# A change to a kernel

A Trainium2 kernel in raw Bass. Each change is traced through the code before it is run; then its result is given, and at the end why.

## The inputs

From the reference program:

~~~python
kernel_name = 'mk_adaln_ffn_d4_seqx_r8_fb1cd3'
~~~

The reference program's inputs, by name, type and shape:

~~~text
x: float32 [4, 256, 256]
fside_BxSxS_0: float32 [4, 256, 256]
cond_512: float32 [4, 64]
L0_cond_w: float32 [256]
L0_cond_u: float32 [256]
L0_ffn_w_gate: float32 [1024, 256]
L0_ffn_w_up: float32 [1024, 256]
L0_ffn_w_down: float32 [256, 1024]
L1_cond_w: float32 [256]
L1_cond_u: float32 [256]
L1_ffn_rw1: float32 [256, 128]
L1_ffn_rw2: float32 [128, 8]
L1_ffn_w1: float32 [8, 256, 1024]
L1_ffn_b1: float32 [8, 1024]
L1_ffn_w2: float32 [8, 1024, 256]
L1_ffn_b2: float32 [8, 256]
L2_cond_w: float32 [256]
L2_cond_u: float32 [256]
L2_ffn_wq_gate: int32 [704, 256]
L2_ffn_s_gate: float32 [704]
L2_ffn_wq_up: int32 [704, 256]
L2_ffn_s_up: float32 [704]
L2_ffn_wq_down: int32 [256, 704]
L2_ffn_s_down: float32 [256]
L3_cond_w: float32 [256]
L3_cond_u: float32 [256]
L3_ffn_ln_w: float32 [256]
L3_ffn_ln_b: float32 [256]
L3_ffn_W1: float32 [1024, 256]
L3_ffn_b1: float32 [1024]
L3_ffn_W2: float32 [256, 1024]
L3_ffn_b2: float32 [256]
~~~

## The kernel

This version passes the check below. Parts that the changes do not touch are left out, as marked.

~~~python
from contextlib import ExitStack
import concourse.bass as bass
from concourse import mybir
P = 128
ALU = mybir.AluOpType
ACT = mybir.ActivationFunctionType
F32 = mybir.dt.float32
F32R = mybir.dt.float32r
BF16 = mybir.dt.bfloat16
I32 = mybir.dt.int32
I16 = mybir.dt.int16
U32 = mybir.dt.uint32
AX = mybir.AxisListType
MAGIC = 1.5 * 2.0 ** 23
def bass_adaln_ffn_stack(nc: bass.Bass, A, out: bass.AP):
    B, S, C = A["x_bsc"].shape[0], 256, 256
    NT = B * S
    T = NT // P
    KC = C // P
# ... lines 20 to 22 left out
    E = A["moe_w1"].shape[0]
# ... lines 24 to 27 left out
    H3 = 1024
    HC3 = H3 // P
    NB = C // 32
    RING = 3
    TILES = (2 * NT + E) // P + E
    with ExitStack() as ctx:
# ... lines 34 to 53 left out
        big = sb("big", [P, 16384])
# ... lines 55 to 60 left out
        identb = sb("identb", [P, P], BF16)
        pick = sb("pick", [P, P], BF16)
        onesf = sb("onesf", [P, P])
        magic = sb("magic", [P, 2])
        w3T = sb("w3T", [P, 2, KC * H3], BF16)
        ps = [ctx.enter_context(nc.psum_tensor(f"bank{i}", [P, 512], F32)) for i in range(8)]
        wgu = big[:, 0:4096].rearrange("p (m k h) -> p m k h", m=2, k=KC)
        wd = big[:, 4096:6144].rearrange("p (c n) -> p c n", c=HC0)
        wgu_t = big[:, 6144:8192].bitcast(BF16).rearrange("p (m k h) -> p m k h", m=2, k=KC)
        wd_t = big[:, 8192:9216].bitcast(BF16).rearrange("p (c n) -> p c n", c=HC0)
        z = big[:, 9216:13312].rearrange("p (t h) -> p t h", t=4)
        q0T = big[:, 13312:14336].bitcast(BF16).rearrange("p (k t) -> p k t", k=KC)
        q2T = [big[:, w:w + 512].bitcast(BF16).rearrange("p (c t) -> p c t", c=HC0) for w in (14336, 14848)]
# ... lines 74 to 76 left out
        dc = [w3T[:, k].bitcast(F32) for k in range(2)]
        r0 = [big[:, 13312:14336], big[:, 14336:15360], yT[:, 0], yT[:, 0]]
        swept = [(df, db, nf, nb), (yT[:, 0], yT[:, 1], big[:, 11264:12288], big[:, 12288:13312])]
        swept += [swept[0], swept[0]]
        gv0 = [gv, big[:, 15360:16384], gv, gv]
        decay0 = [decay, big[:, 9216:9216 + NT + 1], decay, decay]
        silu0 = big[:, 15360:16384].rearrange("p (b n) -> p b n", b=2)
        W2_AT = KC * HI
        EW = W2_AT + IC * C
        hT = [yT[:, k].rearrange("p (c t) -> p c t", c=IC) for k in range(2)]
        W1_AT = RING * EW + NT
        b1r = big[0:E, W1_AT:W1_AT + HI]
        b1s = big[:, W1_AT + W2_AT:W1_AT + W2_AT + IC * TILES].rearrange("p (c j) -> p c j", c=IC)
        w1c = [w3T[:].rearrange("p m n -> p (m n)").bitcast(F32), big[:, W1_AT:W1_AT + W2_AT], y1[:].rearrange("p t c -> p (t c)")]
        gcT = big[0:2 * E, RING * EW:RING * EW + NT]
        yr = [y1[:], g[:, 0].rearrange("p k (a c) -> p (k a) c", c=C)]
# ... lines 93 to 98 left out
        br = scr[:, 6656:7296].bitcast(BF16)
        G = T // 2
        h2T = [big[:, 1536 * j:1536 * (j + 1)].rearrange("p (c t) -> p c t", c=HC2) for j in range(2)]
        silu2 = [big[:, 13824 + 512 * j:14336 + 512 * j] for j in range(3)]
        y3 = [big[:, 3840 + 512 * j:4352 + 512 * j] for j in range(2)]
        res = big[:, 4864:5888].bitcast(BF16).rearrange("p (t c) -> p t c", t=T)
        xh = big[:, 5888:6400].rearrange("p (t c) -> p t c", t=2)
        hb = big[:, 6400:6656].bitcast(BF16).rearrange("p (t c) -> p t c", t=2)
        hq = [big[:, 6656 + 256 * j:6912 + 256 * j].bitcast(BF16).rearrange("p (t c) -> p t c", t=2) for j in range(2)]
        hqT = [big[:, 7168 + 256 * j:7424 + 256 * j].bitcast(BF16).rearrange("p (k t) -> p k t", k=KC) for j in range(2)]
        a3 = [big[:, 7680 + 512 * j:8192 + 512 * j].bitcast(BF16) for j in range(2)]
        gl3 = [big[:, 8704 + 512 * j:9216 + 512 * j].bitcast(BF16) for j in range(2)]
        m3 = big[:, 9728:10752]
# ... lines 112 to 117 stand in the diff
        w3q = v[:].rearrange("p k t -> p (k t)").bitcast(BF16).rearrange("p (m n) -> p m n", m=2)
        r3t = g[:, 1].rearrange("p k t -> p (k t)").rearrange("p (t c) -> p t c", t=T)
        ss = small[:, 0:8]
        amax = small[:, 8:16]
        r_ = small[:, 16:24]
# ... lines 123 to 130 left out
        cb = sb("cb", [2 * E, C])
        xg = sb("xg", [P, 3, C])
        ygT = sb("ygT", [P, 2, KC, P])
        nident = ygT[:, 0, 0]
        yo = sb("yo", [P, 2, C])
        squares0 = [xg[:, j // 2].bitcast(BF16)[:, (j % 2) * C:(j % 2 + 1) * C] for j in range(6)] + \
                   [yo[:, 0].bitcast(BF16)[:, j * C:(j + 1) * C] for j in range(2)]
        zeros = sb("zeros", [P, C])
        tri = sb("tri", [P, P])
        Y1 = nc.dram_tensor("token_rows", (1 + NT, C), F32, kind="Internal").ap()
        YT = nc.dram_tensor("choice_rows", (1 + 2 * NT + E, C), F32, kind="Internal").ap()
# ... lines 142 to 185 left out
        NAMES = """zeroed ld_sgu ld_v ld_small ld_w ld_w3 ld_cb y1_ready y1_tr cum_ready
# ... lines 187 to 192 left out
            down_ready x_l0 sig1 yT_ready rh_ready rh_gelu logits lg_shift lg_exp masks_ready             gate_ready gcT_tr gcT_ready ps1_ready ps2_ready bias_ready l1_done             w3q w3t w3_copy l2_int xt2_tr sig2 y2_ready y2h_ready y2T_ready gu2_ready silu2_ready h2_ready down2 x_l2             r3_tr r3_copy sig3 y3_ready var3 pow3 hq3 hq3_tr hq3T u3_ready a3_ready g3_ready q3_ready
            q3_tr q3T_ready d3_ready ob_ready x_done stored w3_copy2 r3_copy2 bias_added br_ready b1_ready ld_b1 b1_turned b1s_ready w1_ready y1_stored a_ready b_ready rows_ps rows_ready ek_free zero_row""".split()
# ... lines 195 to 197 left out
        ld_yr = [sem(f"ld_yr_{p}") for p in range(G)]
        block = ctx.enter_context(nc.Block())
        HP2 = HC2 // 2
        turns = ["x0"]
        for p in range(G):
            turns += [(p, c, m) for c in range(HP2) for m in range(2)]
            if p == 0:
                turns += ["x1", "x2"]
            elif p + 2 < G:
                turns += [f"x{p + 2}"]
        bias_banks = (3, 4, 5, 7)
        def bank_of(turn):
            return ps[turns.index(turn) % 3]
        def freed(turn):
            n = turns.index(turn) - 3
            if n < 0:
                return None
            last = turns[n]
            if isinstance(last, str):
                return "sig2", int(last[1]) + 1
            return ("h2_ready" if last[2] else "silu2_ready"), HP2 * last[0] + last[1] + 1
        def tile_cols(i):
            return slice(i * P, (i + 1) * P)
        def down_bank(i):
            return ps[4][:, 0:C] if i == T - 1 else ps[2][:, (i % 2) * C:(i % 2 + 1) * C]
# ... lines 223 to 226 left out
        def transpose_w3(pe, te):
            pe.wait_ge(s["w3q"], 2)
            for b in range(4):
                bank = ps[b][:].bitcast(BF16)
                for j in range(8):
                    if b < 2:
                        src = w3q[:, 0, j * C + b * P:j * C + (b + 1) * P]
                    else:
                        c, k = 4 * (b - 2) + j // 2, j % 2
                        src = w3q[:, 1, k * H3:(k + 1) * H3].rearrange("p (i r) -> p r i", r=HC3)[:, c]
                    ins = te.transpose(bank[:, j * P:(j + 1) * P], src, identb[:])
                ins.then_inc(s["w3t"], 1)
        @block.sync
        def _(sp):
            sp.dma_start(cond[:], A["cond"].unsqueeze(0).to_broadcast([P, B, A["cond"].shape[1]])).then_inc(s["ld_small"], 16)
# ... lines 242 to 251 left out
            sp.dma_start(cb[E:2 * E, :], A["moe_b2"]).then_inc(s["ld_b2"], 16)
            sp.dma_start(sgu, A["s_gu"]).then_inc(s["ld_sgu"], 16)
            sp.wait_ge(s["zeroed"], 1)
            sp.dma_start(Y1[0:1, :], zeros[0:1, :]).then_inc(s["zero_row"], 16)
            sp.wait_ge(s["x_l0"], T)
            sp.dma_start(b1r, A["moe_b1"]).then_inc(s["ld_b1"], 16)
            for e in range(E):
# ... lines 259 to 263 left out
                at = (e % RING) * EW
# ... lines 265 to 271 left out
            sp.dma_start(cb[0:E, :], YT[1 + 2 * NT:1 + 2 * NT + E, :]).then_inc(s["ld_cb"], 16)
            sp.wait_ge(s["ratio_ready"], 4)
            sp.wait_ge(s["ps1_ready"], 2 * TILES)
            for p in range(G):
                for k in range(2):
                    at = 1 + k * NT + 2 * p * P
                    sp.dma_start(yr[k][:, 2 * p:2 * p + 2], YT[at:at + 2 * P, :].rearrange("(t p) c -> p t c", p=P)).then_inc(ld_yr[p], 16)
            out_v = out.rearrange("b (s p) c -> p (b s) c", p=P)
            for i in range(T):
                sp.wait_ge(s["x_done"], i + 1)
# ... lines 282 to 284 left out
        def _(pool):
            gp = nc.gpsimd
            steps = [0]
            def link(ins):
                steps[0] += 1
                ins.then_inc(s["pool_step"], 1)
                pool.wait_ge(s["pool_step"], steps[0])
            gp.memset(zeros[:], 0.0).then_inc(s["zeroed"], 1)
# ... lines 293 to 321 left out
            gp.tensor_copy(identb[:], identf[:]).then_inc(s["consts"], 1)
# ... lines 323 to 335 left out
            def bias_term(n):
                if n == 0:
                    link(gp.memset(pick[:], 0.0))
                    for row in (0, 64, 96):
                        link(gp.memset(pick[row:row + 1, :], 1.0))
                    pool.wait_ge(s["ld_l3rows"], 16 * 5)
                    link(gp.tensor_copy(br, brf))
                elif n == 4:
                    gp.tensor_copy(br[96:P], brf[96:P]).then_inc(s["br_ready"], 1)
                    pool.wait_ge(s["br_ready"], 1)
                elif n == 2:
                    link(gp.tensor_copy(br[64:P], brf[64:P]))
                else:
                    part = slice(64, P) if n == 1 else slice(96, P)
                    link(gp.tensor_tensor(brf[part], brf[part], br[part], ALU.subtract))
            for j in range(TILES + 5):
# ... lines 352 to 356 left out
                if j == 5:
                    pool.wait_ge(s["rowo_ready"], 1)
                if j >= 6:
                    pool.wait_ge(yg_stored[(j - 6) % 2], 16 * ((j - 6) // 2 + 1))
                if j >= TILES:
# ... lines 362 to 368 stand in the diff
                                          in_=yo[:, (j - 5) % 2], in_offset=None).then_inc(yg_stored[(j - 5) % 2], 16)
            for p in range(G):
                power(p, s["var3"], p + 1, r_[:, 2 * p:2 * p + 2], ss[:, 2 * p:2 * p + 2], s["pow3"])
        @block.scalar
        def _(act):
            sc = nc.scalar
            steps = [0]
            def link(ins):
                steps[0] += 1
                ins.then_inc(s["act_step"], 1)
                act.wait_ge(s["act_step"], steps[0])
# ... lines 380 to 390 left out
            def decay_of(n):
                if n >= 2:
                    act.wait_ge(s["swept"], 4 if n == 2 else 12)
                sc.activation(decay0[n], template, ACT.Copy, scale=ew[:, n // KC, n % KC:n % KC + 1]).then_inc(s["decay_ready"], 1)
# ... lines 395 to 401 left out
            def ternary(m):
                src = wgu[:, m] if m < 2 else wd
                dst = wgu_t[:, m] if m < 2 else wd_t
                link(sc.activation(src, src, ACT.Identity, bias=magic[:, 0:1], scale=wscale[:, m:m + 1]))
                sc.activation(dst, src, ACT.Sign, bias=magic[:, 1:2]).then_inc(s["w_ternary"], 1)
# ... lines 407 to 409 left out
            for b in range(B):
                ins = sc.activation(decay[:, b * S + 1:(b + 1) * S], tf[:, 2, b:b + 1].to_broadcast([P, S - 1]), ACT.Copy,
# ... lines 412 to 430 left out
            for b in range(B):
                yb = y0t[:, 2 * b:2 * b + 2]
                sc.activation(yb, yb, ACT.Copy, scale=tf[:, 0, b:b + 1]).then_inc(s["sx_ready"], 1)
# ... lines 434 to 470 left out
            def evict(i):
                for h in range(2):
# ... lines 473 to 475 left out
                    sc.activation(q2T[i % 2][:, 4 * h:4 * h + 4], ps[h][:].rearrange("p (c t) -> p c t", c=4),
                                  ACT.Identity, bias=magic[:, 1:2]).then_inc(s["q2T_ready"], 1)
# ... lines 478 to 499 left out
            for i in range(T):
                act.wait_ge(s["x_l0"], i + 1)
                sc.activation(y1[:, i], x[:, i], ACT.Sigmoid).then_inc(s["sig1"], 1)
            for h in range(2):
                for k in range(KC):
                    act.wait_ge(s["y1_tr"], 2 * h + k + 1)
                    sc.activation(yT[:, k, h * 512:(h + 1) * 512], ps[4 + 2 * h + k][:], ACT.Copy).then_inc(s["yT_ready"], 1)
# ... lines 507 to 513 left out
            def copy_gcT(h):
                act.wait_ge(s["gcT_tr"], h + 1)
                sc.activation(gcT[:, h * 512:(h + 1) * 512], ps[6][0:2 * E, :], ACT.Copy).then_inc(s["gcT_ready"], 1)
            def copy_w1(j):
                at = act.value_load(table[0:1, j:j + 1], min_val=0, max_val=(RING - 1) * EW)
# ... lines 519 to 524 left out
                sc.activation(w1c[j % 3], big[:, bass.ds(at, W2_AT)], ACT.Copy).then_inc(s["w1_ready"], 1)
# ... lines 526 to 528 left out
            sc.activation(b1s, ps[5][:, 0:IC * TILES].rearrange("p (c j) -> p c j", c=IC), ACT.Copy).then_inc(s["b1s_ready"], 1)
            def copy_xT(j):
# ... lines 531 to 533 left out
                sc.activation(ygT[:, j % 2].rearrange("p k t -> p (k t)"), ps[0][:, 0:C], ACT.Copy).then_inc(s["xt_copy"], 1)
            def gelu_tile(j):
                if j >= 2:
                    act.wait_ge(s["ps2_ready"], j - 1)
                for c in range(IC):
                    if c % 4 == 0:
                        act.wait_ge(s["ps1_ready"], 2 * j + c // 4 + 1)
                    ins = sc.activation(hT[j % 2][:, c], ps[1 + 2 * (j % 2) + c // 4][:, (c % 4) * P:(c % 4 + 1) * P], ACT.Gelu,
                                        bias=b1s[:, c, j:j + 1])
                    if c % 4 == 3:
                        ins.then_inc(s["h1_ready"], 1)
            def store_yo(j):
# ... lines 546 to 548 left out
                sc.activation(yo[:, j % 2], ps[5 + 2 * (j % 2)][:, 0:C], ACT.Copy).then_inc(s["yo_ready"], 1)
# ... lines 550 to 553 left out
            def load_w3():
                act.wait_ge(s["ek_free"], 1)
                act.dma_start(w3nat[0].rearrange("p (c k) -> p c k", c=HC3),
                              A["w3a"].rearrange("(p c) k -> p c k", c=HC3)).then_inc(s["ld_w3"], 16)
# ... lines 558 to 563 left out
            def load_rows():
                act.wait_ge(s["ratio_ready"], 4)
                for dst, n in ((sdrow, "s_down"), (lnw, "ln_w"), (lnb, "ln_b"), (brf[:, 0:H3], "b3a"), (brf[:, H3:H3 + C], "b3b")):
                    act.dma_start(dst, A[n].unsqueeze(0).to_broadcast([P, A[n].shape[0]])).then_inc(s["ld_l3rows"], 16)
            for j in range(TILES):
                if j == 15:
                    load_w3()
                elif j == 17:
                    load_rows()
                elif j == 18:
                    load_l2()
                gelu_tile(j)
                if j == TILES - 1:
                    sc.preload_act_table(ACT.Sigmoid)
# ... lines 578 to 586 left out
            for b in range(2, 4):
                act.wait_ge(s["w3t"], b + 1)
                sc.activation(w3T[:, 1, (b - 2) * 1024:(b - 1) * 1024], ps[b][:].bitcast(BF16), ACT.Copy).then_inc(s["w3_copy2"], 1)
            for b in range(2, 4):
                act.wait_ge(s["r3_tr"], b + 1)
                sc.activation(r3t[:, 2 * b:2 * b + 2].rearrange("p t c -> p (t c)"), ps[4 + b][:], ACT.Copy).then_inc(s["r3_copy2"], 1)
            def sigmoid_l2(p):
                act.wait_ge(s["xt2_tr"], p + 1)
                sc.activation(yT[:, :, 256 * p:256 * (p + 1)], bank_of(f"x{p}")[:].rearrange("p (k t) -> p k t", k=KC),
                              ACT.Sigmoid).then_inc(s["sig2"], 1)
            def head_y2(p):
# ... lines 598 to 600 left out
                sc.activation(y2r[:, p % 2, 0], yT[:, :, 256 * p:256 * (p + 1)], ACT.Copy).then_inc(s["y2h_ready"], 1)
            def sigmoid_l3(p):
                act.wait_ge(s["x_l2"], p + 1)
                if p >= 2:
                    act.wait_ge(s["y3_ready"], p - 1)
                sc.activation(y3[p % 2], x[:, 2 * p:2 * p + 2].rearrange("p t c -> p (t c)"), ACT.Sigmoid).then_inc(s["sig3"], 1)
            def silu_l2(p, c):
# ... lines 608 to 611 left out
                for j in range(2):
                    ins = sc.activation(silu2[n % 3][:, 256 * j:256 * j + 256], bank_of((p, c, 0))[:, 256 * j:256 * j + 256], ACT.Silu,
                                        scale=sgu[:, 0, 2 * c + j:2 * c + j + 1])
                ins.then_inc(s["silu2_ready"], 1)
            def copy_hqT(p):
# ... lines 617 to 628 stand in the diff
                sc.activation(gl3[i % 2], a3[i % 2], ACT.Gelu_apprx_tanh).then_inc(s["g3_ready"], 1)
            def copy_q3T(i):
                act.wait_ge(s["q3_tr"], i + 1)
                if i >= 2:
# ... lines 633 to 643 stand in the diff
            sc.preload_act_table(ACT.Silu)
            for p in range(G + 2):
                if 1 <= p <= G:
# ... lines 647 to 652 stand in the diff
                    silu_l2(p, 0)
                if p >= 2:
                    copy_q3T(2 * p - 4)
                if p < G:
                    silu_l2(p, 1)
                if p >= 2:
                    copy_ob(2 * p - 4)
                if p >= 1 and p + 1 < G:
                    head_y2(p + 1)
                if p < G:
                    silu_l2(p, 2)
                if p == 0:
# ... lines 665 to 676 stand in the diff
        def _(dve):
            ve = nc.vector
            steps = [0]
            def link(ins):
                steps[0] += 1
                ins.then_inc(s["dve_step"], 1)
                dve.wait_ge(s["dve_step"], steps[0])
# ... lines 684 to 806 left out
            ve.tensor_scalar(ss, ss, 1.0 / C, 1e-6, ALU.mult, ALU.add).then_inc(s["stat_tok"], 1)
# ... lines 808 to 909 left out
            ve.tensor_tensor(lg, l_ps, rmax.unsqueeze(2).to_broadcast([P, T, E]), ALU.subtract).then_inc(s["lg_shift"], 1)
# ... lines 911 to 948 left out
            for k in range(2):
                c = slice(k * T, (k + 1) * T)
                ve.tensor_tensor(in_slot[:, c], iota_r[:].unsqueeze(1).to_broadcast([P, T, P]),
                                 slot_of[:, 1, c].unsqueeze(2).to_broadcast([P, T, P]), ALU.is_equal).then_inc(s["a_ready"], 1)
# ... lines 953 to 993 left out
            for m in range(2):
                w3v = w3nat[m].rearrange("p (n j) -> p n j", j=32)
                half = ex_w[m][:, 1].unsqueeze(2).to_broadcast([P, 64, 32])
# ... lines 997 to 1000 left out
                ve.tensor_tensor(w3q[:, m].rearrange("p (n j) -> p n j", j=32), w3v, half, ALU.subtract).then_inc(s["w3q"], 1)
# ... lines 1002 to 1009 left out
            ve.tensor_tensor(qd, qd, sdrow.unsqueeze(1).to_broadcast([P, HC2, C]), ALU.mult).then_inc(s["l2_int"], 1)
            for b in range(2):
                dve.wait_ge(s["w3t"], b + 1)
                ve.tensor_copy(w3T[:, 0, b * 1024:(b + 1) * 1024], ps[b][:].bitcast(BF16)).then_inc(s["w3_copy"], 1)
# ... lines 1014 to 1017 left out
            ve.tensor_copy(b1t.rearrange("p (r i) -> p r i", r=HC3),
                           br[:, 0:H3].rearrange("p (i r) -> p r i", r=HC3)).then_inc(s["b1_ready"], 1)
            def pair(w, p):
                return w[:, 2 * p:2 * p + 2].rearrange("p t c -> p (t c)")
            def combine(p):
                dve.wait_ge(s["bias_ready"], p + 1)
                ve.tensor_tensor(pair(x, p), pair(x, p), ps[bias_banks[p]][:], ALU.add).then_inc(s["bias_added"], 1)
                for i in (2 * p, 2 * p + 1):
                    dve.wait_ge(ld_yr[p], 32)
                    dve.wait_ge(s["bias_added"], p + 1)
                    link(ve.scalar_tensor_tensor(x[:, i], yr[0][:, i], top[:, 0, i:i + 1], x[:, i], ALU.mult, ALU.add))
                    ve.scalar_tensor_tensor(x[:, i], yr[1][:, i], top[:, 1, i:i + 1], x[:, i], ALU.mult, ALU.add).then_inc(s["l1_done"], 1)
# ... lines 1030 to 1047 left out
            def add_l2(p):
                dve.wait_ge(s["down2"], p + 1)
                dve.wait_ge(s["l1_done"], 2 * p + 2)
                ve.tensor_tensor(pair(x, p), pair(x, p), ps[3][:], ALU.add).then_inc(s["x_l2"], 1)
            def norm_stats(p):
# ... lines 1053 to 1055 left out
                ve.tensor_tensor(pair(res, p), y3[p % 2], pair(r3t, p), ALU.mult).then_inc(s["y3_ready"], 1)
# ... lines 1057 to 1064 left out
            def norm_apply(p):
                for t in range(2):
                    ins = ve.scalar_tensor_tensor(xh[:, t], res[:, 2 * p + t], mv3[:, 2 * p + t, 0:1], lnw, ALU.subtract, ALU.mult)
# ... lines 1068 to 1074 left out
            def norm_scales(p):
# ... lines 1076 to 1081 left out
                ve.tensor_scalar(hinverse.bitcast(I16), bits, -1.0 / 65536, 260.0 * 128, ALU.mult, ALU.add)
                link(ve.tensor_scalar(hunit.bitcast(I16), bits, 1.0 / 65536, -6.0 * 128, ALU.mult, ALU.add))
            def norm_quant(p):
                hb3 = hb.rearrange("p t (n j) -> p (t n) j", j=32)
                link(ve.tensor_tensor(hb3, hb3, hinverse.unsqueeze(2).to_broadcast([P, 16, 32]), ALU.mult))
                link(ve.tensor_scalar(hb.bitcast(I16), hb, 127.0, None, ALU.min))
                if p >= 2:
                    dve.wait_ge(s["hq3_tr"], p - 1)
                ve.tensor_tensor(hq[p % 2].rearrange("p t (n j) -> p (t n) j", j=32), hb3.bitcast(I16),
                                 hunit.unsqueeze(2).to_broadcast([P, 16, 32]), ALU.mult).then_inc(s["hq3"], 1)
                dve.wait_ge(s["hq3"], p + 1)
            unit = ex3[:, 1:3].rearrange("p m n -> p (m n)").bitcast(BF16)[:, 0:P]
            inverse = ex3[:, 1:3].rearrange("p m n -> p (m n)").bitcast(BF16)[:, P:2 * P]
            by_block = [P, 32, 4]
            def gelu_scales(i):
                dve.wait_ge(s["g3_ready"], i + 1)
                top3 = ex3[:, 0, 0:32]
                link(ve.tensor_reduce(top3, gl3[i % 2].rearrange("p (r n q) -> p n r q", r=HC3, q=4), AX.XY, ALU.max, apply_absolute_value=True))
                link(ve.tensor_scalar(top3.bitcast(I32), top3.bitcast(I32), 0x7F800000, None, ALU.bitwise_and))
                link(ve.tensor_scalar(top3, top3, 2.0 ** -120, None, ALU.max))
                bits = top3.bitcast(I32).unsqueeze(2).to_broadcast(by_block)
                ve.tensor_scalar(inverse.bitcast(I16).rearrange("p (n q) -> p n q", q=4), bits, -1.0 / 65536, 260.0 * 128, ALU.mult, ALU.add)
                link(ve.tensor_scalar(unit.bitcast(I16).rearrange("p (n q) -> p n q", q=4), bits, 1.0 / 65536, -6.0 * 128, ALU.mult, ALU.add))
            def gelu_quant(i):
                t = m3[:, 0:512].bitcast(BF16)
                t3 = t.rearrange("p (r i) -> p r i", r=HC3)
                g3 = gl3[i % 2].rearrange("p (r i) -> p r i", r=HC3)
                link(ve.tensor_tensor(t3, g3, inverse.unsqueeze(1).to_broadcast([P, HC3, P]), ALU.mult))
                link(ve.tensor_scalar(t.bitcast(I16), t, 127.0, None, ALU.min))
                if i >= 2:
                    dve.wait_ge(s["q3_tr"], i - 1)
# ... lines 1113 to 1140 stand in the diff
                    gate_l2(p, 1)
                if 1 <= p <= G:
                    norm_scales(p - 1)
                if p < G:
                    gate_l2(p, 2)
                if p >= 1 and p + 1 < G:
# ... lines 1147 to 1166 stand in the diff
        def _(pe):
            te = nc.tensor
            def add_up(bank, n, part, of_den, tiles):
                k = n % KC
                plus, minus = ((g[:, n // KC, k], ek[:, k]) if of_den else (gv0[n], ekv[:, k]))
# ... lines 1172 to 1174 left out
                elif part == 1:
# ... lines 1176 to 1178 left out
                src, unit = ((minus, nident), (plus, identf[:]), (fwd, identf[:]), (bwd, identf[:]))[part]
                for i in tiles:
                    at = i - tiles[0]
                    ins = te.matmul(ps[bank + at // 4][:, (at % 4) * P:(at % 4 + 1) * P], src[:, tile_cols(i)], unit,
                                    start=(part == 0 and at % 4 == 0), stop=(part == 3 and at % 4 == 3))
                if part == 3:
                    ins.then_inc(s["den_ps" if of_den else "num_ps"], 1)
            def add_all(bank, n, of_den, tiles=tuple(range(T))):
                for part in range(4):
                    add_up(bank, n, part, of_den, tiles)
# ... lines 1189 to 1192 left out
            te.matmul(ps[7][:, 0:3], onesf[:], wsum, start=True, stop=True).then_inc(s["wabs_sum"], 1)
# ... lines 1194 to 1201 left out
            def gate_up(i, h):
# ... lines 1203 to 1206 left out
                for m in range(2):
                    for k in range(KC):
                        ins = te.matmul(ps[6 + m - 2 * (n % 2)][:], q0T[:, k, tile_cols(i)],
                                        wgu_t[:, m, k, h * 512:(h + 1) * 512], start=(k == 0), stop=(k == KC - 1))
                ins.then_inc(s["gu_ready"], 1)
            def turn_y0(q):
                for i in (2 * q, 2 * q + 1):
                    pe.wait_ge(s["q_magic"], i + 1)
                    for k in range(KC):
                        ins = te.transpose(ps[4 + (q + 2) % 4][:, k * 256 + (i % 2) * P:k * 256 + (i % 2 + 1) * P],
                                           y0t[:, i, k * P:(k + 1) * P], identf[:])
                ins.then_inc(s["q_tr"], 1)
            def turn(i):
                pe.wait_ge(s["q2_magic"], i + 1)
                for h in range(2):
                    if i >= 1:
                        pe.wait_ge(s["q2T_ready"], 2 * i - 1 + h)
                    for c in range(4):
                        ins = te.transpose(ps[h][:, c * P:(c + 1) * P], z[:, i % 4, (4 * h + c) * P:(4 * h + c + 1) * P], identf[:])
                    ins.then_inc(s["q2_tr"], 1)
            def down(i):
                pe.wait_ge(s["q2T_ready"], 2 * i + 2)
                if i >= 2:
                    pe.wait_ge(s["x_l0"], 2 * (i // 2))
# ... lines 1231 to 1236 stand in the diff
            pe.wait_ge(s["w_ternary"], 3)
            gate_up(0, 0)
            turn_y0(2)
            turn_y0(3)
            gate_up(0, 1)
# ... lines 1242 to 1246 left out
            for p in range(1, T // 2):
# ... lines 1248 to 1254 left out
                elif p == 2:
# ... lines 1256 to 1279 left out
            def ratio_to_tokens(l, bank, dst_sem):
# ... lines 1281 to 1293 left out
            for h in range(2):
                pe.wait_ge(s["yT_ready"], 2 * h + 2)
                for k in range(KC):
                    ins = te.matmul(ps[h][:], rw1[:, k], yT[:, k, h * 512:(h + 1) * 512], start=(k == 0), stop=(k == KC - 1))
                ins.then_inc(s["rh_ready"], 1)
            for i in range(T):
                pe.wait_ge(s["rh_gelu"], i // 4 + 1)
                ins = te.matmul(ps[2][:, i * E:(i + 1) * E], hrT[:, tile_cols(i)], rw2[:], start=True, stop=True)
            ins.then_inc(s["logits"], 1)
            pe.wait_ge(s["masks_ready"], 1)
            te.matmul(ps[3][:, 0:T * E], tri[:], msum, start=True, stop=True)
            te.matmul(ps[3][:, T * E:2 * T * E], onesf[:], msum, start=True, stop=True)
            te.matmul(ps[7][:, 0:2 * T * E], onesf[:], small[:, 320:448], start=True, stop=True).then_inc(s["cum_ready"], 1)
            pe.wait_ge(s["b_ready"], 1)
            for n in range(2 * T):
                pe.wait_ge(s["a_ready"], n // T + 1)
                ins = te.matmul(ps[6][:, 0:2 * TILES], in_slot[:, n], holds[:, n].rearrange("p m j -> p (m j)"),
                                start=(n == 0), stop=(n == 2 * T - 1))
            ins.then_inc(s["rows_ps"], 1)
            def turn_gates(h):
# ... lines 1314 to 1318 left out
                for i in range(4):
                    ins = te.transpose(ps[6][0:2 * E, i * P:(i + 1) * P], gc[:, 4 * h + i].rearrange("p m e -> p (m e)"), identf[:])
                ins.then_inc(s["gcT_tr"], 1)
            def x_transpose(j):
# ... lines 1323 to 1325 left out
                for k in range(KC):
                    ins = te.transpose(ps[0][:, k * P:(k + 1) * P], xg[:, j % 3, k * P:(k + 1) * P], identf[:])
                ins.then_inc(s["xt_ready"], 1)
            def down_tile(j, at):
# ... lines 1330 to 1332 left out
                for c in range(IC):
                    ins = te.matmul(ps[5 + 2 * (j % 2)][:, 0:C], hT[j % 2][:, c], big[:, bass.ds(at + (W2_AT + c * C), C)],
                                    start=(c == 0), stop=(c == IC - 1))
                ins.then_inc(s["ps2_ready"], 1)
            pe.wait_ge(s["table_ready"], 1)
            pe.wait_ge(s["ld_b1"], 16)
# ... lines 1339 to 1345 stand in the diff
                pe.wait_ge(s["w1_ready"], j + 1)
                pe.wait_ge(s["xt_copy"], j + 1)
                if j >= 2:
                    pe.wait_ge(s["h1_ready"], 2 * (j - 1))
                for c in range(IC):
                    for k in range(KC):
                        ins = te.matmul(ps[1 + 2 * (j % 2) + c // 4][:, (c % 4) * P:(c % 4 + 1) * P],
# ... lines 1353 to 1361 left out
                before = at
            down_tile(TILES - 1, before)
            transpose_w3(pe, te)
            pe.wait_ge(s["ratio_ready"], 4)
            pe.wait_ge(s["yo_ready"], TILES)
            ratio_to_tokens(3, 4, s["r3_tr"])
            pe.wait_ge(s["w3_copy"], 2)
# ... lines 1369 to 1381 stand in the diff
                    of, count = freed(f"x{p}")
                    pe.wait_ge(s[of], count)
                for k in range(KC):
                    for t in range(2):
                        ins = te.transpose(bank_of(f"x{p}")[:, k * 256 + t * P:k * 256 + (t + 1) * P],
                                           x[:, 2 * p + t, k * P:(k + 1) * P], identf[:])
                ins.then_inc(s["xt2_tr"], 1)
            def gate_up_l2(p, c, m):
                if freed((p, c, m)):
                    of, count = freed((p, c, m))
                    pe.wait_ge(s[of], count)
                for part in range(2):
                    if c == 0 and m == 0:
                        pe.wait_ge(s["y2T_ready" if part else "y2h_ready"], p + 1)
                    for j in range(2):
                        for k in range(KC):
                            ins = te.matmul(bank_of((p, c, m))[:, j * 256:(j + 1) * 256], qgu[:, m, k, (2 * c + j) * P:(2 * c + j + 1) * P],
                                            y2r[:, p % 2, part, k], start=(part == 0 and j == 0 and k == 0),
                                            stop=(part == 1 and j == 1 and k == KC - 1))
                ins.then_inc(s["gu2_ready"], 1)
            def down_l2(p, t):
                pe.wait_ge(s["h2_ready"], HP2 * (p + 1))
                if p >= 1:
                    pe.wait_ge(s["x_l2"], p)
                for c in range(HC2):
                    ins = te.matmul(ps[3][:, t * C:(t + 1) * C], h2T[p % 2][:, c, t * P:(t + 1) * P], qd[:, c],
                                    start=(c == 0), stop=(c == HC2 - 1))
                if t:
                    ins.then_inc(s["down2"], 1)
            def norm_to_channels(p):
                pe.wait_ge(s["hq3"], p + 1)
                if p >= 1:
                    pe.wait_ge(s["q3T_ready"], 2 * p - 1)
                for k in range(KC):
                    for t in range(2):
                        ins = te.transpose(ps[6][:].bitcast(BF16)[:, k * 256 + t * P:k * 256 + (t + 1) * P],
                                           hq[p % 2][:, t, k * P:(k + 1) * P], identb[:])
                ins.then_inc(s["hq3_tr"], 1)
            def up_l3(i):
                pe.wait_ge(s["hq3T"], i // 2 + 1)
                for h in range(2):
                    if i >= 1:
                        pe.wait_ge(s["a3_ready"], 2 * i - 1 + h)
                    elif h == 0:
                        pe.wait_ge(s["b1_ready"], 1)
                    for k in range(KC):
                        te.matmul(ps[4 + h][:], hqT[i // 2 % 2][:, k, (i % 2) * P:(i % 2 + 1) * P],
                                  w3T[:, 0, k * H3 + h * 512:k * H3 + (h + 1) * 512], start=(k == 0), stop=False)
                    te.matmul(ps[4 + h][:], pick[:], b1t[:, h * 512:(h + 1) * 512], start=False, stop=True).then_inc(s["u3_ready"], 1)
            def turn_l3(i):
                pe.wait_ge(s["q3_ready"], i + 1)
                if i == 0 or i % 2 and i + 1 < T:
                    pe.wait_ge(s["hq3T"], (i + 3) // 2)
                else:
                    pe.wait_ge(s["q3T_ready"], i)
                for c in range(HC3):
                    ins = te.transpose(ps[6][:].bitcast(BF16)[:, c * P:(c + 1) * P], q3[i % 2][:, c * P:(c + 1) * P], identb[:])
                ins.then_inc(s["q3_tr"], 1)
            def down_l3(i):
                pe.wait_ge(s["q3T_ready"], i + 1)
                if i >= 1:
                    pe.wait_ge(s["ob_ready"], i)
                else:
                    pe.wait_ge(s["bias_added"], G)
# ... lines 1446 to 1453 stand in the diff
                if p < G:
                    gate_up_l2(p, 0, 0)
                    gate_up_l2(p, 0, 1)
                if p >= 2:
# ... lines 1458 to 1483 stand in the diff
    import concourse.bacc as bacc
    from concourse.bass_utils import run_bass_kernel_spmd as run
    a = {k: np.asarray(w) for k, w in inputs.items()}
    B, S, C = a["x"].shape
    def cols(w):
        return np.moveaxis(w.reshape(*w.shape[:-1], -1, 128), -1, 0)
    def pad_last(w, n):
        return np.concatenate([w, np.zeros((*w.shape[:-1], n - w.shape[-1]), w.dtype)], -1)
    hq = -(-a["L2_ffn_s_gate"].shape[0] // 128) * 128
    arrays = {
        "x_bsc": a["x"],
        "xT": a["x"].reshape(B * S, C).T,
        "kT": a["fside_BxSxS_0"].reshape(B * S, C).T,
# ... lines 1497 to 1521 left out
    A = {n[3:]: nc.dram_tensor(n, w.shape, mybir.dt.from_np(w.dtype), kind="ExternalInput").ap()
         for n, w in arrays.items()}
    out = nc.dram_tensor("out_x", (B, S, C), F32, kind="ExternalOutput").ap()
# ... lines 1525 to 1527 left out
~~~

## The check

Each version is built for the chip and then run in the instruction-level simulator with its race detector on. The run must end, and the outputs must be finite and agree with the reference within bounds. A version can fail by a data race, a semaphore race, a deadlock, NaN or inf, wrong values, a read of memory that it has not written, or a refusal by the build. The simulator fills memory that was never written with NaN and refuses most reads of bytes that still belong to an earlier tile.

## Change 1, to the kernel above

~~~diff
--- before.py
+++ after.py
@@ -112,6 +112,7 @@
         q3 = [big[:, 10752 + 512 * j:11264 + 512 * j].bitcast(BF16) for j in range(2)]
         q3T = [big[:, 11776 + 512 * j:12288 + 512 * j].bitcast(BF16).rearrange("p (c t) -> p c t", c=HC3) for j in range(2)]
         ob = [big[:, 12800 + 128 * j:12928 + 128 * j].bitcast(BF16) for j in range(2)]
+        ob_pair = big[:, 12800:13056].bitcast(BF16)
         ob2 = big[:, 13056:13184].bitcast(BF16)
         b1t = big[:, 13312:13824].bitcast(BF16)
         w3nat = [ek[:].rearrange("p k t -> p (k t)"), ekv[:].rearrange("p k t -> p (k t)")]
@@ -362,7 +363,9 @@
                     if j == TILES:
                         for b in range(3):
                             pool.wait_ge(ld_xg[b], 16 * (TILES // 3))
-                    bias_term(j - TILES)
+                        bias_term(0)
+                    if j < TILES + 4:
+                        bias_term(j - TILES + 1)
                 if j >= 5:
                     pool.wait_ge(s["yo_ready"], j - 4)
                     gp.indirect_dma_start(out=YT, out_offset=bass.IndirectOffsetOnAxis(ap=rowo[:, j - 5:j - 4], axis=0),
@@ -617,12 +620,13 @@
                 act.wait_ge(s["hq3_tr"], p + 1)
                 sc.activation(hqT[p % 2], ps[6][:].bitcast(BF16)[:, 0:512].rearrange("p (k t) -> p k t", k=KC),
                               ACT.Copy).then_inc(s["hq3T"], 1)
+            def copy_u3(i):
+                for h in range(2):
+                    act.wait_ge(s["u3_ready"], 2 * i + h + 1)
+                    if i >= 2:
+                        act.wait_ge(s["g3_ready"], i - 1)
+                    sc.activation(a3[i % 2][:, h * 512:(h + 1) * 512], ps[4 + h][:], ACT.Copy).then_inc(s["a3_ready"], 1)
             def gelu_l3(i):
-                for h in range(2):
-                    n = 2 * i + h
-                    act.wait_ge(s["u3_ready"], n + 1)
-                    ins = sc.activation(a3[i % 2][:, h * 512:(h + 1) * 512], ps[4 + h][:], ACT.Copy)
-                    ins.then_inc(s["a3_ready"], 1)
                 act.wait_ge(s["a3_ready"], 2 * i + 2)
                 if i >= 2:
                     act.wait_ge(s["q3_ready"], i - 1)
@@ -633,11 +637,17 @@
                     act.wait_ge(s["d3_ready"], i - 1)
                 sc.activation(q3T[i % 2], ps[6][:].bitcast(BF16).rearrange("p (c t) -> p c t", c=HC3),
                               ACT.Copy).then_inc(s["q3T_ready"], 1)
+            def copy_last(h):
+                act.wait_ge(s["q3_tr"], T + h)
+                act.wait_ge(s["d3_ready"], T - 2)
+                c = slice(4 * h, 4 * h + 4)
+                sc.activation(q3T[(T - 1) % 2][:, c], ps[6][:].bitcast(BF16).rearrange("p (c t) -> p c t", c=HC3)[:, c],
+                              ACT.Copy).then_inc(s["q3T_ready"], 1)
             def copy_ob(i):
                 act.wait_ge(s["d3_ready"], i + 1)
                 if i >= 2:
                     act.wait_ge(s["x_done"], i - 1)
-                sc.activation(ob[i % 2], ps[7][:, 0:C], ACT.Copy).then_inc(s["ob_ready"], 1)
+                sc.activation(ob[(i + 1) % 2], ps[7][:, 0:C], ACT.Copy).then_inc(s["ob_ready"], 1)
             act.wait_ge(s["ld_sgu"], 16)
             sigmoid_l2(0)
             head_y2(0)
@@ -647,6 +657,8 @@
                     sigmoid_l3(p - 1)
                 if p >= 1 and p + 1 < G:
                     sigmoid_l2(p + 1)
+                if 1 <= p < G:
+                    sc.preload_act_table(ACT.Silu)
                 if p >= 3:
                     copy_ob(2 * p - 5)
                 if p < G:
@@ -665,12 +677,23 @@
                     sigmoid_l2(1)
                     head_y2(1)
                 if 1 <= p <= G:
+                    sc.preload_act_table(ACT.Gelu_apprx_tanh)
+                if 2 <= p <= G:
+                    gelu_l3(2 * p - 3)
+                if 1 <= p <= G:
                     copy_hqT(p - 1)
-                    sc.preload_act_table(ACT.Gelu_apprx_tanh)
+                    copy_u3(2 * p - 2)
                     gelu_l3(2 * p - 2)
-                if p >= 2:
+                if 1 <= p < G:
+                    sc.preload_act_table(ACT.Sigmoid)
+                if p == G + 1:
+                    copy_last(0)
+                    copy_last(1)
+                elif p >= 2:
                     copy_q3T(2 * p - 3)
                 if 1 <= p <= G:
+                    copy_u3(2 * p - 1)
+                if p == G:
                     gelu_l3(2 * p - 1)
             copy_ob(T - 1)
         @block.vector
@@ -1113,28 +1136,41 @@
                 ve.tensor_tensor(q3[i % 2].rearrange("p (r i) -> p r i", r=HC3), t3.bitcast(I16),
                                  unit.unsqueeze(1).to_broadcast([P, HC3, P]), ALU.mult).then_inc(s["q3_ready"], 1)
                 dve.wait_ge(s["q3_ready"], i + 1)
+            def last_quant(h):
+                half = slice(4 * h, 4 * h + 4)
+                i = T - 1
+                t = m3[:, 0:512].bitcast(BF16)[:, 512 * h:512 * h + 512]
+                t3 = t.rearrange("p (r i) -> p r i", r=4)
+                link(ve.tensor_tensor(t3, gl3[i % 2].rearrange("p (r i) -> p r i", r=HC3)[:, half],
+                                      inverse.unsqueeze(1).to_broadcast([P, 4, P]), ALU.mult))
+                link(ve.tensor_scalar(t.bitcast(I16), t, 127.0, None, ALU.min))
+                dve.wait_ge(s["q3_tr"], i - 1)
+                ve.tensor_tensor(q3[i % 2].rearrange("p (r i) -> p r i", r=HC3)[:, half], t3.bitcast(I16),
+                                 unit.unsqueeze(1).to_broadcast([P, 4, P]), ALU.mult).then_inc(s["q3_ready"], 1)
+            def finish_pair(i):
+                dve.wait_ge(s["ob_ready"], i + 2)
+                at = slice(i, i + 2)
+                link(ve.tensor_tensor(ob_pair, ob_pair, res[:, at].rearrange("p t c -> p (t c)"), ALU.add))
+                ve.tensor_tensor(x[:, at].rearrange("p t c -> p (t c)"), x[:, at].rearrange("p t c -> p (t c)"), ob_pair,
+                                 ALU.add).then_inc(s["x_done"], 2)
+                dve.wait_ge(s["x_done"], i + 2)
             def finish_tile(i):
                 dve.wait_ge(s["ob_ready"], i + 1)
-                link(ve.tensor_tensor(ob2, ob[i % 2], res[:, i], ALU.add))
+                link(ve.tensor_tensor(ob2, ob[(i + 1) % 2], res[:, i], ALU.add))
                 ve.tensor_tensor(x[:, i], x[:, i], ob2, ALU.add).then_inc(s["x_done"], 1)
                 dve.wait_ge(s["x_done"], i + 1)
             dve.wait_ge(s["ld_sgu"], 16)
             combine(0)
             scale_y2(0)
             rest_y2(0)
+            combine(1)
             for p in range(G + 2):
-                if 1 <= p <= G:
-                    add_l2(p - 1)
-                if 3 <= p <= G:
-                    finish_tile(2 * p - 5)
                 if 1 <= p <= G:
                     norm_stats(p - 1)
                 if p >= 1 and p + 1 < G:
                     scale_y2(p + 1)
                 if p < G:
                     gate_l2(p, 0)
-                if p == 0:
-                    combine(1)
                 if 1 <= p <= G:
                     norm_apply(p - 1)
                 if p < G:
@@ -1147,20 +1183,28 @@
                     rest_y2(p + 1)
                 if 1 <= p <= G:
                     norm_quant(p - 1)
-                if 2 <= p <= G:
-                    finish_tile(2 * p - 4)
+                if 3 <= p <= G:
+                    finish_pair(2 * p - 5)
+                elif p == 2:
+                    finish_tile(0)
                 if p >= 2:
                     gelu_scales(2 * p - 3)
-                if p >= 2:
+                if p == G + 1:
+                    last_quant(0)
+                    last_quant(1)
+                elif p >= 2:
                     gelu_quant(2 * p - 3)
-                if 1 <= p <= G:
-                    gelu_scales(2 * p - 2)
-                    gelu_quant(2 * p - 2)
                 if p == 0:
                     scale_y2(1)
                     rest_y2(1)
                 if p + 2 < G:
                     combine(p + 2)
+                if 1 <= p <= G:
+                    gelu_scales(2 * p - 2)
+                if p < G:
+                    add_l2(p)
+                if 1 <= p <= G:
+                    gelu_quant(2 * p - 2)
             for i in range(T - 3, T):
                 finish_tile(i)
         @block.tensor
@@ -1231,6 +1275,9 @@
                 for c in range(HC0):
                     ins = te.matmul(down_bank(i), q2T[i % 2][:, c], wd_t[:, c], start=(c == 0), stop=(c == HC0 - 1))
                 ins.then_inc(s["down_ready"], 1)
+            def keep_clock(bank, n):
+                for _ in range(n):
+                    te.matmul(ps[bank][:], identb[:], zeros[:].bitcast(BF16), start=True, stop=True)
             low, high = (0, 1, 2, 3), (4, 5, 6, 7)
             turn_y0(0)
             turn_y0(1)
@@ -1339,7 +1386,9 @@
             for c in range(IC):
                 ins = te.matmul(ps[5][:, c * TILES:(c + 1) * TILES], b1r[:, c * P:(c + 1) * P], of_tile[0:E, :], start=True, stop=True)
             ins.then_inc(s["b1_turned"], 1)
+            keep_clock(3, 3)
             x_transpose(0)
+            keep_clock(3, 2)
             before = None
             for j in range(TILES):
                 at = pe.value_load(table[0:1, j:j + 1], min_val=0, max_val=(RING - 1) * EW)
@@ -1369,13 +1418,14 @@
             pe.wait_ge(s["w3_copy2"], 2)
             pe.wait_ge(s["r3_copy"], 2)
             pe.wait_ge(s["r3_copy2"], 2)
+            keep_clock(6, 8)
             pe.wait_ge(s["ld_b2"], 16)
             pe.wait_ge(s["ld_cb"], 16)
             pe.wait_ge(s["gcT_ready"], 2)
-            for i in range(T):
-                ins = te.matmul(ps[bias_banks[i // 2]][:, (i % 2) * C:(i % 2 + 1) * C], gcT[:, tile_cols(i)], cb[:], start=True, stop=True)
-                if i % 2:
-                    ins.then_inc(s["bias_ready"], 1)
+            def bias(p):
+                for i in (2 * p, 2 * p + 1):
+                    ins = te.matmul(ps[bias_banks[p]][:, (i % 2) * C:(i % 2 + 1) * C], gcT[:, tile_cols(i)], cb[:], start=True, stop=True)
+                ins.then_inc(s["bias_ready"], 1)
             def x_to_channels(p):
                 pe.wait_ge(s["l1_done"], 2 * p + 2)
                 if freed(f"x{p}"):
@@ -1446,8 +1496,24 @@
                 for c in range(HC3):
                     te.matmul(ps[7][:, 0:C], q3T[i % 2][:, c], w3T[:, 1, c * C:(c + 1) * C], start=(c == 0), stop=False)
                 te.matmul(ps[7][:, 0:C], pick[:], br[:, H3:H3 + C], start=False, stop=True).then_inc(s["d3_ready"], 1)
+            def turn_last(h):
+                pe.wait_ge(s["q3_ready"], T + h)
+                pe.wait_ge(s["q3T_ready"], T - 1)
+                for c in range(4 * h, 4 * h + 4):
+                    ins = te.transpose(ps[6][:].bitcast(BF16)[:, c * P:(c + 1) * P], q3[(T - 1) % 2][:, c * P:(c + 1) * P], identb[:])
+                ins.then_inc(s["q3_tr"], 1)
+            def down_last():
+                pe.wait_ge(s["ob_ready"], T - 1)
+                for c in range(HC3):
+                    if c % 4 == 0:
+                        pe.wait_ge(s["q3T_ready"], T + c // 4)
+                    te.matmul(ps[7][:, 0:C], q3T[(T - 1) % 2][:, c], w3T[:, 1, c * C:(c + 1) * C], start=(c == 0), stop=False)
+                te.matmul(ps[7][:, 0:C], pick[:], br[:, H3:H3 + C], start=False, stop=True).then_inc(s["d3_ready"], 1)
+            for p in range(G):
+                bias(p)
             x_to_channels(0)
             pe.wait_ge(s["l2_int"], 1)
+            keep_clock(6, 9)
             for p in range(G + 2):
                 if p >= 1 and p + 1 < G:
                     x_to_channels(p + 1)
@@ -1458,26 +1524,35 @@
                     turn_l3(2 * p - 4)
                 if p < G:
                     gate_up_l2(p, 1, 0)
+                    gate_up_l2(p, 1, 1)
+                if p >= G:
+                    keep_clock(0, 3)
                 if p >= 2:
                     down_l3(2 * p - 4)
                 if p < G:
-                    gate_up_l2(p, 1, 1)
                     gate_up_l2(p, 2, 0)
                     gate_up_l2(p, 2, 1)
-                if 1 <= p <= G:
-                    norm_to_channels(p - 1)
-                    up_l3(2 * p - 2)
                 if p == 0:
                     x_to_channels(1)
                 if p < G:
                     down_l2(p, 0)
-                if p >= 2:
+                if p == G:
+                    keep_clock(0, 16)
+                if 1 <= p <= G:
+                    norm_to_channels(p - 1)
+                    up_l3(2 * p - 2)
+                if p < G:
+                    down_l2(p, 1)
+                if p == G + 1:
+                    keep_clock(0, 8)
+                    turn_last(0)
+                    turn_last(1)
+                    down_last()
+                elif p >= 2:
                     turn_l3(2 * p - 3)
                 if 1 <= p <= G:
                     up_l3(2 * p - 1)
-                if p < G:
-                    down_l2(p, 1)
-                if p >= 2:
+                if 2 <= p <= G:
                     down_l3(2 * p - 3)
 def kernel(**inputs):
     import numpy as np
~~~

### Trace

1. The hunks, in order.
- `ob_pair`: words 12800:13056 of `big`, covering `ob[0]` then `ob[1]`.
- Pool: `bias_term(0..4)` move one trip earlier.
- ACT: `gelu_l3` splits into `copy_u3` and `gelu_l3`; new `copy_last` reads `ps[6]` by halves; `copy_ob` writes `ob[(i + 1) % 2]`.
- ACT loop: table preloads added, odd `gelu_l3` deferred one trip.
- DVE: `last_quant`, `finish_pair`, `finish_tile` slot swap; `combine(1)`, `add_l2` and the gelu steps move.
- PE: `keep_clock` writes banks 3, 6, 0; `bias(p)`; `turn_last` writes `ps[6]` by halves; `down_last`; loop reordered.

2. Sizes. `bias_banks` has 4 entries for `range(G)`, so G = 4, T = 8, NT = 1024. HC3 = 8. The loops run p = 0..5. `ps[6][:].bitcast(BF16)` is 1024 bf16 per partition, 2 KiB, the whole bank.

3. Pool. At j = TILES: `bias_term(0)`, then `bias_term(1)`; at TILES+1, +2, +3: terms 2, 3, 4. The order 0..4 is kept, each term is linked, and the `ld_xg` waits still come first. `br_ready` is incremented once.

4. `ob` slots. `copy_ob(i)` writes `ob[(i+1)%2]`. `finish_pair(i)` runs at p = 3, 4 with i = 1, 3. Tile 1 lands in `ob[0]`, tile 2 in `ob[1]`, matching `res[:, 1:3]` in `ob_pair` order; tiles 3 and 4 likewise. `finish_tile` covers 0 at p = 2 and 5, 6, 7 at the end. `x_done` runs 1, 3, 5, 6, 7, 8. `copy_ob(3)` waits `x_done >= 2`, met at 3; `copy_ob(4)` waits 3; `copy_ob(5)` waits 4, met at 5; `copy_ob(6)` waits 5; `copy_ob(7)` waits 6. Each wait lands on or after the finish that last read the slot. `finish_pair(1)` waits `ob_ready >= 3`, which covers both halves.

5. `a3`, `gl3`. `copy_u3(i)` waits `g3_ready >= i - 1`, the gelu of tile i-2, last reader of `a3[i % 2]`. ACT order is u3(0), g(0), u3(1) at p = 1; g(1), u3(2), g(2), u3(3) at p = 2; and g(5), u3(6), g(6), u3(7), g(7) at p = 4. Each gelu runs once, in tile order, so `g3_ready` keeps its meaning. `gelu_l3(7)` waits `q3_ready >= 6`, tile 5's quantisation, last reader of `gl3[1]`.

6. Is there a cycle among the queues? Trip p = 3 by hand. PE: `turn_l3(2)` needs `q3_ready` 3, from DVE's last step of p = 2. `down_l3(2)` needs `ob_ready` 2 from `copy_ob(1)`, early in ACT p = 3, which needs `d3_ready` 2 from PE p = 2. `norm_to_channels(2)` needs `hq3` 3 from DVE p = 3 `norm_quant(2)`, ahead of `finish_pair(1)`. That pair needs `copy_ob(2)`, which needs `down_l3(2)`, earlier on PE. `gelu_scales(3)` needs ACT `gelu_l3(3)`, issued before `copy_hqT(2)`. `turn_l3(3)` needs `q3_ready` 4 and `hq3T` 3, both now reachable. `add_l2(3)` needs `down_l2(3, 1)`, issued before `turn_l3(3)`. Trip p = 5: `copy_ob(5)` needs `x_done` 4, given by `finish_pair(3)` at DVE p = 4; `copy_ob(6)` needs 5, the same increment. `down_last` needs `ob_ready` 7 from `copy_ob(6)`, issued before `copy_last(0)`. No cycle appears in these trips. The waits inside `gate_l2`, `norm_stats` and `scale_y2` are left out.

7. `keep_clock` operands. `zeros` is [P, 256] fp32, 512 bf16 after the bitcast; the output is [128, 512] fp32, one bank; `identb` is bf16. The shapes are legal. `zeros` is written by the first Pool memset; the PE waits on constants are left out.

8. `keep_clock` banks.
- `keep_clock(6, 8)`: `ratio_to_tokens(3, 4, ...)` fills banks 4 to 7, whose copies are covered by `r3_copy >= 2` and `r3_copy2 >= 2` just above. The `copy_gcT` reads of `ps[6]` come earlier on ACT than the copies behind `r3_copy2`.
- `keep_clock(6, 9)`: `bias_banks` is (3, 4, 5, 7), so bank 6 is idle until `norm_to_channels(0)`.
- `keep_clock(0, ...)` at p = 4, 5: with chunks 0..2, `turns` has 28 entries; index 27, turn (3, 2, 1), is the last user of bank 0. It is freed by `h2_ready` 12, and `down_l2(3, 0)` waits `HP2 * 4` = 12 in p = 3, before any of these writes.
- `keep_clock(3, 3)` and `(3, 2)`: `ps[3]` last held the sums behind `cum_ready`; their DVE readers are left out. PE has waited on `b_ready` and `table_ready` by then.

9. `down_l2(p, 0)` writes `ps[3]` after `x_l2 >= p`; `add_l2(p-1)` now sits at the end of DVE trip p-1, and that wait orders it. For p = 0 the reader of `ps[3]` is `combine(0)`, covered through `l1_done >= 2` in `x_to_channels(0)`. `up_l3(0)` writes banks 4, 5 after `hq3` 1, which DVE raises at p = 1, after `combine(2)` at p = 0.

10. `last_quant`. `q3_ready` is 7 after tile 6, 8 after h = 0, 9 after h = 1. The halves of `t` are disjoint, bf16 columns 0:512 and 512:1024. `q3_tr >= 6` frees `q3[1]` from tile 5. Tiles 0..6 give `q3_tr` 7 and `q3T_ready` 7.

11. Does anything separate the two halves in bank 6? `turn_last(0)` waits `q3_ready >= 8`, `q3T_ready >= 7`, writes bf16 columns 0:512 of `ps[6]`, and raises `q3_tr` to 8. `copy_last(0)` waits `q3_tr >= 8` and `d3_ready >= 6`, reads those columns on all 128 partitions, and raises `q3T_ready` to 8. `turn_last(1)` waits `q3_ready >= 9` and `pe.wait_ge(s["q3T_ready"], T - 1)`, which is 7 again, already met, then writes columns 512:1024 of the same bank. The value 9 comes from DVE `last_quant(1)`, whose only outside wait is `q3_tr >= 6`; it does not depend on `copy_last(0)`. PE first waits for `q3T_ready >= 8` inside `down_last`, after both turns. So the ScalarE read of `ps[6]` and the TensorE write into it are unordered. The Trainium skill, "PSUM — Partial Sum Buffer", states that two engines on one bank and quadrant collide even at disjoint columns, with wrong reads, and that the guard goes by bank rather than address. This is a bank conflict.

12. The rest of the tail. `copy_last(1)` waits `q3_tr >= 9`. `down_last` reads `q3T[1]` chunks 0..3 after `q3T_ready` 8 and chunks 4..7 after 9, and writes `ps[7]` after `ob_ready` 7. `d3_ready >= 6` frees `q3T[1]` from tile 5; `d3_ready` ends at 8 for `copy_ob(7)`. These accesses are ordered.

13. Weighing. Steps 3 to 10 and 12 close on quoted waits, apart from the left-out lines noted in steps 6 to 8. Step 11 does not close: the missing order between `copy_last(0)` and `turn_last(1)` on bank 6 is a property of the waits and holds on every schedule. The bytes are disjoint, so the forecast rests on the bank rule. The expected first failure is a data race in the form of a PSUM bank conflict on `ps[6]` at the last tile.

Verdict before the run: it fails with a data race (chance of passing: 24 in 100).

### Result

The version failed with a data race.

~~~text
PsumBankConflict: PSUM bank conflict (core 0): Activation READ(bank6) and the earlier PE WRITE(bank6) both use PSUM bank 6, partitions 0-31, and nothing orders them: the earlier instruction is PE instruction #1707 and engine Activation is only synchronized with PE instructions through #1703.
Prior Instruction I-6536 :  PE Matmult out=[dt.bfloat16@bank6_set+896:[[1024, 128], [1, 128]]] in=[dt.bfloat16@identb_set:[[128, 128], [1, 128]], dt.bfloat16@big_set+23424:[[32768, 128], [1, 128]]] start_tensor_calc=True stop_tensor_calc=True is_transpose=True tile_size=(128, 128) tile_position=(0, 0)  update:S[q3_tr]++1
Current Instruction I-1973 : ACT Activation wait:S[d3_ready]>=6 out=[dt.bfloat16@big_set+24576:[[32768, 128], [1, 512]]] in=[dt.bfloat16@bank6_set:[[1024, 128], [1, 512]], 0, 1, 0] func=ActivationFunctionType.Copy  update:S[q3T_ready]++1
~~~

## Trying a fix

Step 11 found this fault. PE #1707 writes at offset 896, the c = 7 transpose of `turn_last(1)`; ACT's `bank6` read of 512 columns is `copy_last(0)`, synchronized only through #1703. The second turn must wait for that copy; q3T_ready 8 signals it.

~~~diff
--- before.py
+++ after.py
@@ -1499,5 +1499,5 @@
             def turn_last(h):
                 pe.wait_ge(s["q3_ready"], T + h)
-                pe.wait_ge(s["q3T_ready"], T - 1)
+                pe.wait_ge(s["q3T_ready"], T - 1 + h)
                 for c in range(4 * h, 4 * h + 4):
                     ins = te.transpose(ps[6][:].bitcast(BF16)[:, c * P:(c + 1) * P], q3[(T - 1) % 2][:, c * P:(c + 1) * P], identb[:])
~~~

`turn_last(0)` still waits for 7; `turn_last(1)` now waits for 8, the increment of `copy_last(0)`, which needs only `q3_tr` 8 and `d3_ready` 6, both raised earlier on PE. So the bank changes hands without a cycle, and `copy_last(1)` still follows `q3_tr` 9. `last_quant(1)` can still overlap the first copy. The remaining risk is a later fault in the final `down_last`, `copy_ob(7)` or `finish_tile` calls, whose printed waits appear complete. Chance of passing: 88 in 100.

The patched version passed the check.

The run confirms that the order between `copy_last(0)` and `turn_last(1)` was missing; the patched version was not run on a chip. The patch cures the fault. It gives up the second transposes' overlap with the first copy, though "must wait" is too strong: bank 0, idle here, would do. In "needs only `q3_tr` 8 and `d3_ready` 6", ACT's queue also puts `copy_ob(6)` first, needing `d3_ready` 7 and `x_done` 5.

## Why change 1 failed

The deciding rule is in the Trainium skill, "PSUM — Partial Sum Buffer": the accesses of two engines are to be kept apart by bank and quadrant, not by address. Before the change, `turn_l3` raised `q3_tr` only after all eight transposes, and `copy_q3T` waited for that.

By that page, when the two accesses meet in time on a chip, it raises `PSUM_COLLISION`, the run ends with status 1004, and the read may return wrong data (not run).

The trace in hindsight. Step 11 decided it and holds. Step 1 is false in two items: `bias_term(0)` stays at j = TILES, and only terms 1 to 4 move one trip earlier, as step 3 has it; and `gelu_l3(7)` is not deferred but stays at p = 4, as step 5 has it. In step 3, "each term is linked" is false of `bias_term(4)`, which is ordered by its own wait on `br_ready` instead. None of this bore on the result.

The result settles step 13's doubt: the checker flags disjoint columns of one bank. Steps 6, 7 and 8 rested partly on left-out lines. In step 8, HP2 = 3 was inferred from the calls, and the place of `copy_gcT` on ACT was assumed, its call sites being unprinted. The patched version leaves the `keep_clock` calls, the `ob` swap and the loop order alone and passes, so the simulator reports no fault there; no run tested any of them alone.

To carry over. When a PE write and its ScalarE evacuation are split into halves so that they overlap, check which PSUM bank and quadrant each half occupies. The second half needs another bank, other quadrants, or an order against the first half's copy, since disjoint columns of one bank and quadrant still collide.
